# A change to a kernel

A Trainium2 kernel in raw Bass. Each change is traced through the code before it is run; then its result is given, and at the end why.

## The inputs

From the reference program:

~~~python
kernel_name = 'mk_adaln_d1_jaxref_r4_5ee368'
~~~

The reference program's inputs, by name, type and shape:

~~~text
L0_attn_x: float32 [4, 512, 512]
L0_attn_wq: float32 [512, 3072]
L0_attn_wkv_a: float32 [512, 192]
L0_attn_wkv_b: float32 [128, 4096]
L0_attn_wo: float32 [2048, 512]
L0_ffn_wa: float32 [512, 16]
L0_ffn_rg: float32 [16, 512, 256]
L0_ffn_rgb: float32 [16, 256]
L0_ffn_rw1: float32 [16, 512, 256]
L0_ffn_rb1: float32 [16, 256]
L0_ffn_rw2: float32 [16, 256, 512]
L0_ffn_rb2: float32 [16, 512]
L0_ffn_sg: float32 [2, 512, 256]
L0_ffn_sgb: float32 [2, 256]
L0_ffn_sw1: float32 [2, 512, 256]
L0_ffn_sb1: float32 [2, 256]
L0_ffn_sw2: float32 [2, 256, 512]
L0_ffn_sb2: float32 [2, 512]
L0_c: float32 [4, 512]
L0_wmod: float32 [512, 3072]
~~~

## The kernel

This version passes the check below. Parts that the changes do not touch are left out, as marked.

~~~python
from contextlib import ExitStack
import numpy as np
import concourse.bass as bass
from concourse import mybir
ALU = mybir.AluOpType
ACT = mybir.ActivationFunctionType
AX = mybir.AxisListType
F32 = mybir.dt.float32
F32R = mybir.dt.float32r
BF16 = mybir.dt.bfloat16
I32 = mybir.dt.int32
U32 = mybir.dt.uint32
B, S, D = 4, 512, 512
H, NOPE, ROPE, VD, LORA = 16, 128, 64, 128, 128
E, SH, F = 16, 2, 256
P = 128
DC = D // P
FC = F // P
TB = S // P
# ... lines 20 to 27 left out
NBLK = (B * S * TOP - E) // PB + E
NE = E + SH
VECS = 6
class Chain:
    def __init__(self, eng, sem, base=0):
        self.eng, self.sem, self.base, self.n = eng, sem, base, 0
    def after(self, ins):
        ins.then_inc(self.sem, 1)
# ... lines 36 to 39 left out
class Kernel:
    def __init__(self, nc, ctx, ins, out):
        self.nc, self.ctx, self.out = nc, ctx, out
        self.ins = ins
# ... lines 44 to 51 left out
        self.qpe_d = d("qpe_d", [B, H * HALF // P, P, P // HALF, S], F32)
        self.mhl_d = d("mhl_d", [H // 2, P, 2, 2, D], F32)
        self.w1s_d = d("w1s_d", [NE, P, DC, 2, 2 * F], F32)
        self.w2s_d = d("w2s_d", [NE, P, FC, 2, D], F32)
# ... lines 56 to 61 stand in the diff
    def sb(self, name, shape, dt, ctx=None):
        return (ctx or self.ctx).enter_context(self.nc.sbuf_tensor(name, shape, dt))
    def ps(self, name, shape, dt, ctx):
        return ctx.enter_context(self.nc.psum_tensor(name, shape, dt))
    def sem(self, name):
        self.sems.append(self.nc.alloc_semaphore(name=name))
        return self.sems[-1]
# ... lines 69 to 73 left out
def split3(nc, out, pairs):
    last = None
    for n, (sh, sl, mh, ml) in enumerate(pairs):
# ... lines 77 to 80 left out
class Front:
    def __init__(self, K, ctx):
        sb = lambda n, s, d: K.sb(n, s, d, ctx)
# ... lines 84 to 89 left out
        self.half = sb("f_half", [P, TB], F32)
# ... lines 91 to 93 left out
    def stats(self, nc, dve, b, x, seen):
# ... lines 95 to 100 left out
        dve.sem_inc(self.step_v, 1)
# ... lines 102 to 105 left out
        nc.vector.tensor_scalar(self.ve[:, :], self.mv[:, :, 1], EPS, None, ALU.add).then_inc(self.var_ok, 1)
    def norm(self, nc, dve, b, x):
        dve.wait_ge(self.rstd_ok, b + 1)
        for t in range(TB):
            m = nc.vector.tensor_scalar(x[:, t], x[:, t], self.mv[:, t, 0:1], self.rs[:, t:t + 1], ALU.subtract, ALU.mult)
        m.then_inc(self.x_n, 1)
    def rstd(self, nc, pool, b):
        pool.wait_ge(self.var_ok, b + 1)
        nc.gpsimd.tensor_tensor(self.rs[:, :], self.ve[:, :], self.half[:, :], ALU.pow).then_inc(self.rstd_ok, 1)
class Batch:
# ... lines 116 to 128 left out
        self.K = K
    def load_w(self, sp, g, u):
        sp.dma_start(self.wqk[:, u].rearrange("p s c n -> p (s c n)").bitcast(F32),
                     self.K.wqk_d[bass.ds(g % H, 1)].rearrange("a p s c n -> p (a s c n)")).then_inc(self.w_in[u], 16)
# ... lines 133 to 135 left out
    def raw(self, sp, b, e, q, shared):
# ... lines 137 to 140 left out
        ins = self.K.ins
        for n, src in enumerate((ins["L0_ffn_" + g_][one, row, :], ins["L0_ffn_" + w_][one, row, :],
                                 ins["L0_ffn_" + d_][one, f_, o:o + D // 2])):
            sp.dma_start(self.rw[:, b, n * F:(n + 1) * F], src.rearrange("a p f -> (a p) f")).then_inc(self.raw_in[b], 16)
# ... lines 145 to 153 left out
        sb = lambda n, s, d: K.sb(n, s, d, ctx)
# ... lines 155 to 166 left out
def stage_front(K, N, X, A, W, modcol):
# ... lines 168 to 180 left out
    with ExitStack() as ctx:
        sb = lambda n, s, d: K.sb(n, s, d, ctx)
# ... lines 183 to 224 left out
        def sync(sp):
            def load_x(b):
                sp.dma_start(xs[b % 2][:, :, :], K.ins["L0_attn_x"][batch(b)].rearrange("(t p) n -> p t n", p=P)).then_inc(X.x_in[b % 2], 16)
            def load(h):
# ... lines 229 to 231 left out
                sp.dma_start(W.wkv[:, u], K.ins["L0_attn_wkv_b"][:, h * KVD:(h + 1) * KVD]).then_inc(in_s[u], 16)
                sp.dma_start(W.wo[:, u], K.ins["L0_attn_wo"][h * VD:(h + 1) * VD, :]).then_inc(in_s[u], 16)
# ... lines 234 to 269 left out
            sp.dma_start(K.ident[:, :], K.ins["c_const"][0]).then_inc(const_in, 16)
            sp.dma_start(cs, K.ins["L0_c"]).then_inc(c_in, 16)
            load_x(0)
            load_mod(0)
            sp.dma_start(wcst[:, :, :], K.ins["L0_attn_wkv_a"].rearrange("(c p) n -> p c n", p=P)).then_inc(wc_in, 16)
# ... lines 275 to 279 left out
            sp.dma_start(maskf, K.ins["c_const"][1]).then_inc(mask_in, 16)
            load_x(1)
            load(1)
            sp.dma_start(N.rows[:, :, :], K.ins["c_rope"].rearrange("a p n -> p a n")).then_inc(t_in, 16)
# ... lines 284 to 327 left out
        def gpsimd(pool):
            def add(b, g):
                pool.wait_ge(q_rd, b * NG + g + 3)
                nc.gpsimd.tensor_tensor(qr[:, g % 2, 0], qc[:, 0, 0], qc[:, 1, 1], ALU.subtract)
                nc.gpsimd.tensor_tensor(qr[:, g % 2, 1], qc[:, 0, 1], qc[:, 1, 0], ALU.add).then_inc(rot, 1)
            def q_low(b, g):
                pool.wait_ge(q_hi, b * NG + g + 1)
                nc.gpsimd.tensor_tensor(qs[:, g % 2, 1::2], qr[:, g % 2], qs[:, g % 2, 0::2].bitcast(F32),
                                        ALU.subtract).then_inc(q_lo, 1)
            nc.gpsimd.memset(X.half[:, :], -0.5).then_inc(X.pch, 1)
# ... lines 338 to 350 left out
        def scalar(act):
# ... lines 352 to 359 left out
            def q_high(b, g):
                act.wait_ge(rot, b * NG + g + 2)
                act.wait_ge(out_q[g % 2], (b * 2 + g // 2) * 16 + 16)
                nc.scalar.activation(qs[:, g % 2, 0::2], qr[:, g % 2], ACT.Copy).then_inc(q_hi, 1)
            def take(h):
                act.wait_ge(tr, h + 1)
                nc.scalar.activation(W.wqT[:, :], pw, ACT.Copy).then_inc(ev, 1)
                nc.scalar.activation(W.kvT[:, :], pm[:, 0:KVD], ACT.Copy).then_inc(ev, 1)
            def high(h):
# ... lines 369 to 372 left out
                nc.scalar.activation(W.hl[:, u, 0], pw, ACT.Copy).then_inc(s_hi, 1)
                nc.scalar.activation(W.ml[:, u, 0], pm, ACT.Copy).then_inc(s_hi, 1)
            def latents(b):
# ... lines 376 to 378 left out
                nc.scalar.activation(ck(b, 0)[:, 0], pc[:, 0], ACT.Copy).then_inc(c_hi, 1)
            def rope_key(b):
                act.wait_ge(k_rot, b + 1)
                nc.scalar.activation(ck(b, 1)[:, 0], kr, ACT.Copy).then_inc(k_hi, 1)
            def turned(b):
# ... lines 384 to 386 left out
                nc.scalar.activation(cr(b)[:, :, 0], pc[:, 0].rearrange("p (t n) -> p t n", t=TB), ACT.Copy).then_inc(r_hi, 1)
            for u in range(2):
                act.sem_inc(out_h[u], 16)
                act.sem_inc(out_q[u], 16)
            act.sem_inc(out_k, KST)
            act.sem_inc(out_c, 16)
# ... lines 393 to 395 left out
            nc.scalar.activation(wc[:, :, 0, 0:P], wcst[:, :, 0:LORA], ACT.Copy).then_inc(w_hi, 1)
            for e in range(2):
                part = wcst[:, :, LORA + e:NC:2]
                for i in range(2):
                    o = P + (e * 2 + i) * HALF
                    nc.scalar.activation(wc[:, :, 0, o:o + HALF], part, ACT.Copy).then_inc(w_hi, 1)
# ... lines 402 to 408 left out
            for c in range(DC):
                for e in range(2):
                    nc.scalar.activation(wpe[:, c, 0, :, e].rearrange("p g (h r) -> p g h r", r=HALF),
                                         wst[:, c, e::2].rearrange("p (g h r) -> p g h r", h=GH, r=HALF),
                                         ACT.Copy).then_inc(w_hi, 1)
# ... lines 414 to 433 left out
        def last_query(act):
            act.wait_ge(rot, B * NG + 1)
            act.wait_ge(out_q[1], B * NG // 2 * 16)
            nc.scalar.activation(qs[:, 1, 0::2], qr[:, 1], ACT.Copy).then_inc(q_hi, 1)
        def vector(dve):
# ... lines 439 to 446 left out
            def h_whole_low(b, c):
                v = b % 2
                dve.wait_ge(h_hi, b * DC + c + 1)
                nc.vector.tensor_scalar(hf[:, c % 2], px[:, c % 2], mc[:, v, 1, c:c + 1], mc[:, v, 0, c:c + 1],
                                        ALU.mult, ALU.add).then_inc(h_full, 1)
                dve.wait_ge(h_full, b * DC + c + 1)
                nc.vector.tensor_tensor(hT[v][:, c, 1], hf[:, c % 2], hT[v][:, c, 0].bitcast(F32), ALU.subtract).then_inc(h_lo, 1)
            def low(h):
                u = h % 2
                dve.wait_ge(s_hi, 2 * h + 1)
                nc.vector.tensor_tensor(W.hl[:, u, 1], pw, W.hl[:, u, 0].bitcast(F32), ALU.subtract).then_inc(s_lo, 1)
                dve.wait_ge(s_hi, 2 * h + 2)
                nc.vector.tensor_tensor(W.ml[:, u, 1], pm, W.ml[:, u, 0].bitcast(F32), ALU.subtract).then_inc(s_lo, 1)
            def mod_row(v):
# ... lines 461 to 464 left out
                if v == 4:
                    nc.vector.tensor_scalar(m, pr, 1.0, None, ALU.add).then_inc(mod_ev, 1)
# ... lines 467 to 475 left out
                dve.sem_inc(mod_ok, 1)
            def latents(b):
                dve.wait_ge(c_hi, b + 1)
                nc.vector.tensor_tensor(ck(b, 0)[:, 1], pc[:, 0], ck(b, 0)[:, 0].bitcast(F32), ALU.subtract).then_inc(c_lo, 1)
            def rope_key(b):
# ... lines 481 to 486 left out
                nc.vector.tensor_tensor(kr, qc[:, 0, 0], qc[:, 1, 0], ALU.add).then_inc(k_rot, 1)
            def rope_key_low(b):
                dve.wait_ge(k_hi, b + 1)
                nc.vector.tensor_tensor(ck(b, 1)[:, 1], kr, ck(b, 1)[:, 0].bitcast(F32), ALU.subtract).then_inc(k_lo, 1)
            def turned(b):
                dve.wait_ge(r_hi, b + 1)
                nc.vector.tensor_tensor(cr(b)[:, :, 1], pc[:, 0].rearrange("p (t n) -> p t n", t=TB),
                                        cr(b)[:, :, 0].bitcast(F32), ALU.subtract).then_inc(r_lo, 1)
# ... lines 495 to 670 left out
class SecondNorm:
    def __init__(self, K, ctx):
        self.K = K
        sb = lambda n, s, d: K.sb(n, s, d, ctx)
# ... lines 675 to 678 left out
        self.rows = sb("n_rows", [P, 4, D], F32)
# ... lines 680 to 684 left out
        self.half = sb("n_half", [P, TB], F32)
# ... lines 686 to 690 left out
    def prepare(self, pool):
        nc, ins = self.K.nc, self.K.ins["L0_ffn_sb2"]
# ... lines 693 to 701 left out
        K = self.K
# ... lines 703 to 705 left out
    def steps(self, pool, b, n, base, freed=None, ready=None):
        K, nc, tt = self.K, self.K.nc, self.K.nc.gpsimd.tensor_tensor
# ... lines 708 to 710 left out
        def tiles(out, a, b_, op, sem):
            for i in range(0, TB, size):
                ins = tt(out[:, i:i + size], a[:, i:i + size], b_(i), op)
# ... lines 714 to 748 left out
    def stats(self, dve, n, fresh=True):
# ... lines 750 to 754 left out
        dve.sem_inc(self.step, 1)
# ... lines 756 to 758 left out
        nc.vector.tensor_scalar(self.ve[:, :], self.mv[:, :, 1], EPS, None, ALU.add).then_inc(self.var_ok, 1)
def stage_attention(K, N, X, A, front, rotated, mask_z):
# ... lines 761 to 768 left out
    with ExitStack() as ctx:
        sb = lambda n, s, d: K.sb(n, s, d, ctx)
# ... lines 771 to 845 left out
        with nc.Block() as block:
            @block.sync
            def _(sp):
# ... lines 849 to 851 left out
                def load_m(n, v):
                    sp.dma_start(mh[:, v].rearrange("p u s n -> p (u s n)").bitcast(F32),
                                 K.mhl_d[bass.ds(n % PAIRS, 1)].rearrange("a p u s n -> (a p) (u s n)")).then_inc(mh_in[v], 16)
                def keep(b, e, q):
                    one, o = bass.ds(e, 1), q % 2 * (D // 2)
                    sp.dma_start(K.w1s_d[one, :, q].rearrange("a p s f -> (a p) s f"),
                                 ws[:, b, :, 0:2 * F].bitcast(F32)).then_inc(ws_out[b], 16)
                    sp.dma_start(K.w2s_d[one, :, q // 2, :, o:o + D // 2].rearrange("a p s n -> (a p) s n"),
                                 ws[:, b, :, 2 * F:CW].bitcast(F32)).then_inc(ws_out[b], 16)
# ... lines 861 to 910 left out
            def _(pool):
# ... lines 912 to 930 left out
                pool.sem_inc(landed_h, 1)
                pool.wait_ge(b_in[1], 32)
                pool.sem_inc(landed, 1)
# ... lines 934 to 938 left out
                for b in range(1, B):
# ... lines 940 to 946 left out
                    pool.sem_inc(landed_c, 1)
                    if b + 1 < B:
                        pool.wait_ge(h_in[(b + 1) % 2], 16 * (b // 2 + 1))
                        pool.sem_inc(landed_h, 1)
                        pool.wait_ge(b_in[(b + 1) % 2], 32 * (b // 2 + 1))
                        pool.sem_inc(landed, 1)
# ... lines 953 to 961 left out
            def _(act):
# ... lines 963 to 967 left out
                def shares(g):
                    act.wait_ge(rc, g + 1)
                    for i in range(TB):
                        nc.scalar.activation(pr[i], pr[i], ACT.Copy, scale=rinv[:, i:i + 1]).then_inc(nr, 1)
                def q_high(g):
                    act.wait_ge(qp, g + 1)
                    nc.scalar.activation(qT[:, 0], psX[:, :], ACT.Copy, scale=SCALE).then_inc(q_hi, 1)
                def o_high(g, n, s, fresh):
# ... lines 976 to 978 left out
                    nc.scalar.activation(oT[:, s, 0], psY[:, :], ACT.Copy).then_inc(o_hi, 1)
                def p_high(g):
                    for k, (src, dst, _) in enumerate(groups):
                        act.wait_ge(pt, g * 3 + k + 1)
                        nc.scalar.activation(pT[:, 0, dst], src, ACT.Copy).then_inc(p_hi, 1)
                def split_high(b, i):
                    act.wait_ge(raw_in[b], (i // 2) * 48 + 48)
                    act.wait_ge(ws_out[b], (i // 2) * 32 + 32)
                    nc.scalar.activation(ws[:, b, 0], rw[:, b], ACT.Copy).then_inc(sp_hi, 1)
# ... lines 988 to 1006 left out
                for b in range(2):
                    act.sem_inc(ws_out[b], 32)
# ... lines 1009 to 1013 left out
            def _(dve):
                front_vector(dve)
                for landed_ in (landed_h, landed, landed_c):
                    dve.sem_inc(landed_, 1)
                for credit in (o_lo, p_lo):
                    dve.sem_inc(credit, 1)
                dve.sem_inc(ac, TB)
                for s in range(2):
                    nc.vector.memset(pT[:, s, ZERO:ZERO + P].bitcast(U32), 0).then_inc(zero, 1)
                dve.wait_ge(mask_z, 2)
                def softmax(g, between):
                    for i in range(TB):
                        dve.wait_ge(sc, g * 4 + max(i + 1, 2))
                        dve.sem_inc(step_d, 1)
# ... lines 1028 to 1034 left out
                def q_low(g):
                    dve.wait_ge(q_hi, g + 1)
                    nc.vector.scalar_tensor_tensor(out=qT[:, 1], in0=psX[:, :], scalar=SCALE, in1=qT[:, 0].bitcast(F32),
                                                   op0=ALU.mult, op1=ALU.subtract).then_inc(q_lo, 1)
                def o_low(g, s):
                    dve.wait_ge(o_hi, g + 1)
                    nc.vector.tensor_tensor(oT[:, s, 1], psY[:, :], oT[:, s, 0].bitcast(F32), ALU.subtract).then_inc(o_lo, 1)
                def p_low(g):
                    for k, (src, dst, _) in enumerate(groups):
                        dve.wait_ge(p_hi, g * 3 + k + 1)
                        nc.vector.tensor_tensor(pT[:, 1, dst], src, pT[:, 0, dst].bitcast(F32), ALU.subtract).then_inc(p_lo, 1)
                def split_low(b, i):
                    dve.wait_ge(sp_hi, i + 1)
                    nc.vector.tensor_tensor(ws[:, b, 1], rw[:, b], ws[:, b, 0].bitcast(F32), ALU.subtract).then_inc(sp_lo, 1)
                def add_out(n, t, src=psZ[:, :]):
# ... lines 1050 to 1053 left out
                    nc.vector.tensor_tensor(acc[:, t], src, acc[:, t], ALU.add).then_inc(ac, 1)
# ... lines 1055 to 1082 left out
            def _(pe):
# ... lines 1084 to 1151 left out
                pe.sem_inc(ot, 1)
# ... lines 1153 to 1156 left out
                for i, (n, t) in enumerate(rest):
                    output(n, n % 2, t, ends[i % 2], 1 if i else 0)
def stage_ffn(K, N):
    nc = K.nc
    NU = SH * FC
    LAST = B - 1
    RS = 3
    XS = 4
# ... lines 1165 to 1167 left out
    with ExitStack() as ctx:
        sb = lambda n, s, d, c=ctx: K.sb(n, s, d, c)
        w1 = sb("s_w1", [P, SH, DC, 2, 2 * F], F32R)
# ... lines 1171 to 1177 left out
        gbr = sb("s_gb", [P, D], F32)
        with ExitStack() as own:
            lt = sb("s_lt", [2 * E, S], F32, own)
        oh = sb("s_oh", [P, XS, P], F32R)
        with ExitStack() as own:
            hx = sb("s_hx", [P, 2, TB, D], F32, own)
# ... lines 1184 to 1190 stand in the diff
        waf = sb("s_waf", [P, DC, E], F32)
        wa = sb("s_wa", [P, DC, P], F32R)
        two = sb("s_two", [2 * E, E], F32)
        wt = sb("s_wt", [P, TOP, NT], F32)
        pos = sb("s_pos", [P, TOP, NT], I32)
        be1, slot = sb("s_be1", [P, NBLK], I32), sb("s_slot", [P, NBLK], I32)
# ... lines 1197 to 1201 left out
        m1, m2, mt = sb("s_m1", [P, NT], F32), sb("s_m2", [P, NT], F32), sb("s_mt", [P, NT], F32)
        cnti = sb("s_cnti", [P, 2, E], I32)
        nb, first, base = sb("s_nb", [P, E], F32), sb("s_first", [P, E], F32), sb("s_base", [P, E], F32)
        bef = sb("s_bef", [P, 2, NBLK], F32)
# ... lines 1206 to 1212 stand in the diff
        af, oh1, oh2, t1, rank = (wide(n) for n in range(5))
        tt = free[:, 5 * NT * E:5 * NT * E + E * E].rearrange("p (e f) -> p e f", f=E)
        cmp = free[:, 0:NBLK * E].rearrange("p (k e) -> p k e", e=E)
        yo = N.t[:, 0:2]
        y2 = N.t[:, 3].rearrange("p (u f) -> p u f", u=2)
        rev = small[:, 0:E]
        before = small[:, E:E + E * E].rearrange("p (e f) -> p e f", f=E)
        blk = small[:, E + E * E:E + E * E + NBLK]
        gb4 = N.h
        total = [N.rows, N.t, N.acc, N.x]
        turns = [*range(2 * TB, LAST * TB), *range(2 * TB), *range(LAST * TB, NT)]
        AHEAD = 3
        pg = K.ps("s_pg", [P, 2, 2, S], F32, ctx)
        po = K.ps("s_po", [P, 2, D], F32, ctx)
# ... lines 1227 to 1229 left out
        py = pl[:, 0:FC * PB]
        pgf = pg[:, :, :, :].rearrange("p a b n -> p (a b) n")
        sem = lambda n: K.sem("s_" + n)
        many = lambda n, c: [K.sem(f"s_{n}{i}") for i in range(c)]
        hx_in, sw1_in, sw2_in, wa_in = many("hx_in", 2), many("sw1_in", SH), many("sw2_in", SH), sem("wa_in")
        gb_in, bt_in, bt_out, c_in, br_in = sem("gb_in"), sem("bt_in"), sem("bt_out"), sem("c_in"), sem("br_in")
# ... lines 1236 to 1240 left out
        sh_o, so_ok, base_ok = sem("sh_o"), sem("so_ok"), sem("base_ok")
        dch, sig, mb_ok, ranks, zero = sem("dch"), sem("sig"), sem("mb_ok"), sem("ranks"), sem("zero")
        pos_ok, tab_ok = sem("pos_ok"), sem("tab_ok")
        xs_out = many("xs_out", B)
        pre1_in, pre2_in, rw1_in, rw2_in = many("pre1_in", RS), many("pre2_in", RS), many("rw1_in", RS), many("rw2_in", RS)
        landed1, landed2 = sem("landed1"), sem("landed2")
# ... lines 1247 to 1253 stand in the diff
        N.sems("s_")
        turn = lambda c, b: b * DC + c
        spot = lambda c, b: po[:, 1] if b and c % 2 else (px[:, :] if b else pgf[:, c])
        def blocks(eng, step):
# ... lines 1258 to 1266 left out
        def left(j, u, n):
            return not isinstance(j, int) or j * XS + u + n < NBLK
# ... lines 1269 to 1273 left out
        with nc.Block() as block:
            @block.sync
            def _(sp):
                def rows(b, s):
# ... lines 1278 to 1284 left out
                                     K.w2s_d[e].rearrange("p f s n -> p (f s n)")).then_inc(s2, 16)
                def sums(b):
                    sp.dma_start(bt[:, :, :], K.base_d[b].rearrange("t p n -> p t n")).then_inc(bt_in, 16)
                def gbs(b):
                    sp.dma_start(gbr[:, :], K.mod_d[b:b + 1, 5 * D:6 * D].broadcast_to([P, D])).then_inc(gb_in, 16)
# ... lines 1290 to 1295 stand in the diff
                sp.dma_start(waf[:, :, :], K.ins["L0_ffn_wa"].rearrange("(c p) e -> p c e", p=P)).then_inc(wa_in, 16)
                sp.dma_start(bst[0:SH], K.ins["L0_ffn_sgb"]).then_inc(wa_in, 16)
                sp.dma_start(bst[SH:2 * SH], K.ins["L0_ffn_sb1"]).then_inc(wa_in, 16)
                weights(w1[:, 0], None, E, sw1_in[0], None)
                rows(1, 1)
                sp.wait_ge(x_t, DC)
                rows(2, 0)
# ... lines 1303 to 1308 left out
                sp.wait_ge(up, NU)
                weights(ring1[:, 0], ring2[:, 0], 0, pre1_in[0], pre2_in[0])
                sp.wait_ge(base3, 1)
                sp.dma_start(small, K.ins["c_small"].broadcast_to([P, NS])).then_inc(c_in, 16)
# ... lines 1313 to 1321 stand in the diff
                sums(1)
                sp.wait_ge(up, 2 * NU)
                weights(ring1[:, 1], None, 1, pre1_in[1], None)
                sp.wait_ge(xs_out[2], 16 * TB * TOP)
                rows(0, 0)
# ... lines 1327 to 1330 left out
                sp.wait_ge(up, 3 * NU)
                weights(ring1[:, 2], None, 2, pre1_in[2], None)
                for b in range(B):
                    sp.wait_ge(xs_out[b], 16 * TB * TOP)
# ... lines 1335 to 1340 stand in the diff
                for b in range(B):
                    sp.dma_start(gb4[:, b], K.mod_d[b:b + 1, 5 * D:6 * D].broadcast_to([P, D])).then_inc(g4_in, 16)
# ... lines 1343 to 1348 stand in the diff
                def step(j, u):
                    k = j * XS + u
                    if left(j, u, XS):
                        sp.wait_ge(tr, k + 1)
# ... lines 1353 to 1358 stand in the diff
                store(NBLK - 1, (NBLK - 1) % 2)
                sp.wait_ge(tr, NBLK)
                load_sum(0)
                for v in range(2):
# ... lines 1363 to 1365 left out
                for i, t in enumerate(turns):
# ... lines 1367 to 1371 left out
            def _(pool):
                N.chain = Chain(pool, N.pch)
                nc.gpsimd.memset(ones[:, :], 1.0).then_inc(zero, 1)
                N.steps(pool, LAST, 0, N.x[:, :, :], acc_free, h3_ok)
                pool.sem_inc(base3, 1)
                def spread(b, src):
                    for t in range(TB):
                        for k in range(TOP):
                            n = b * TB + t
                            pool.indirect_dma_start(out=K.xs_d, out_offset=bass.IndirectOffsetOnAxis(ap=pos[:, k, n:n + 1], axis=0),
# ... lines 1382 to 1387 left out
                spread(LAST, N.h)
                pool.wait_ge(hx_in[0], 48)
                spread(0, hx[:, 0])
                for e in range(RS):
                    pool.wait_ge(pre1_in[e], 16)
                    pool.sem_inc(landed1, 1)
                    pool.wait_ge(pre2_in[e], 16)
                    pool.sem_inc(landed2, 1)
                pool.wait_ge(tab_ok, 1)
                def expert(e, i, s):
                    pool.wait_ge(oo, pool.value_load(lead[0:1, bass.ds(e - 2, 1)], min_val=1, max_val=NBLK))
                    pool.sem_inc(step_p, 1)
                    pool.dma_start(ring1[:, s].rearrange("p c s n -> p (c s n)").bitcast(F32),
                                   K.w1s_d[bass.ds(e, 1)].rearrange("a p c s n -> (a p) (c s n)")).then_inc(rw1_in[s], 16)
                    pool.dma_start(ring2[:, s].rearrange("p f s n -> p (f s n)").bitcast(F32),
                                   K.w2s_d[bass.ds(e, 1)].rearrange("a p f s n -> (a p) (f s n)")).then_inc(rw2_in[s], 16)
                    pool.wait_ge(rw1_in[s], i * 16)
                    pool.sem_inc(landed1, 1)
                    pool.wait_ge(rw2_in[s], i * 16)
                    pool.sem_inc(landed2, 1)
# ... lines 1408 to 1425 left out
            def _(act):
                def h_high(b, c):
                    act.wait_ge(x_t, turn(c, b) + 1)
                    nc.scalar.activation(hT[:, b, c, 0], spot(c, b), ACT.Copy).then_inc(h_hi, 1)
                def logits(b):
                    act.wait_ge(lg, b + 1)
                    src = px if b == LAST else po[:, 0]
                    nc.scalar.activation(lt[:, :], src[0:2 * E, :], ACT.Copy).then_inc(lt_ok, 1)
                def gelu(b, m):
# ... lines 1435 to 1438 left out
                    elif b:
                        act.wait_ge(base_ok, b * TB - 1 + m)
                    nc.scalar.activation(ys[:, m % 2], pg[:, m % 2, 0], ACT.Gelu, bias=bT[:, m % FC, m // FC:m // FC + 1]).then_inc(ge, 1)
                def y_high(b, m):
                    act.wait_ge(y_ok, b * NU + m + 1)
                    nc.scalar.activation(yT[:, m, 0], ys[:, m % 2], ACT.Copy).then_inc(y_hi, 1)
# ... lines 1445 to 1448 left out
                nc.scalar.activation(wa[:, :, 0:E], waf[:, :, :], ACT.Copy).then_inc(wa_hi, 1)
# ... lines 1450 to 1462 left out
                h_high(LAST, 0)
                h_high(LAST, 1)
                logits(2)
                y_high(0, 3)
                h_high(LAST, 2)
                h_high(LAST, 3)
                logits(LAST)
# ... lines 1470 to 1477 left out
                    y_high(2, m)
                def one_hot(k, u):
                    nc.scalar.activation(oh[:, u], sel[:, bass.ds(k, 1)].broadcast_to([P, P]), ACT.Copy).then_inc(oh_ok, 1)
                def x_high(k, u):
# ... lines 1482 to 1491 stand in the diff
                x_high(0, 0)
                def step(j, u):
                    k = j * XS + u
                    if left(j, u, 1):
                        if past(j, u, 1):
                            act.wait_ge(fo, k)
                        x_high(k + 1, u + 1)
                    if past(j, u, 2):
# ... lines 1500 to 1506 stand in the diff
                        act.wait_ge(bs_ok, 1)
                    nc.scalar.activation(eT[:, u % 2, 0], py.rearrange("p (f n) -> p f n", f=FC), ACT.Copy).then_inc(e_hi, 1)
                blocks(act, step)
                def scaled(i):
                    t = turns[i]
# ... lines 1512 to 1514 left out
                    nc.scalar.activation(at[:, i % NA], got[:, i % (RS * XS) * TOP], ACT.Copy, scale=wt[:, 0, t:t + 1]).then_inc(a_ok, 1)
                act.wait_ge(oo, NBLK)
                for m in range(NU):
                    gelu(LAST, m)
                    y_high(LAST, m)
# ... lines 1520 to 1524 left out
            def _(dve):
                over = lambda a: a.unsqueeze(2).broadcast_to([P, NT, E])
                under = lambda a: a.unsqueeze(1).broadcast_to([P, NT, E])
                tt_, v = nc.vector.tensor_tensor, nc.vector
                ch = Chain(dve, dch)
                def h_low(b, c):
                    dve.wait_ge(h_hi, turn(c, b) + 1)
                    tt_(hT[:, b, c, 1], spot(c, b), hT[:, b, c, 0].bitcast(F32), ALU.subtract).then_inc(h_lo, 1)
                def times(b, m):
# ... lines 1534 to 1536 left out
                    v.scalar_tensor_tensor(out=ys[:, m % 2], in0=pg[:, m % 2, 1], scalar=bT[:, m % FC, SH + m // FC:SH + m // FC + 1],
                                           in1=ys[:, m % 2], op0=ALU.add, op1=ALU.mult).then_inc(y_ok, 1)
                def y_low(b, m):
                    dve.wait_ge(y_hi, b * NU + m + 1)
                    tt_(yT[:, m, 1], ys[:, m % 2], yT[:, m, 0].bitcast(F32), ALU.subtract).then_inc(y_lo, 1)
                def update(b, t):
                    n = b * TB + t
                    dst, gb = (bt[:, t], gbr[:, :]) if b < LAST else (N.x[:, t], gb4[:, b])
                    if t == 0:
                        if b < LAST:
# ... lines 1547 to 1551 left out
                    tt_(ys[:, t % 2], po[:, t % 2], gb, ALU.mult).then_inc(so_ok, 1)
                    dve.wait_ge(so_ok, n + 1)
                    tt_(dst, dst, ys[:, t % 2], ALU.add).then_inc(base_ok, 1)
                def best(m, hot):
# ... lines 1556 to 1568 left out
                    else:
                        tt_(mb[:, :, :], oh1, oh2, ALU.add).then_inc(mb_ok, 1)
# ... lines 1571 to 1579 left out
                def places():
# ... lines 1581 to 1584 left out
                    dve.sem_inc(pos_ok, 1)
# ... lines 1586 to 1594 left out
                def tables():
# ... lines 1596 to 1601 left out
                    ch.after(v.tensor_scalar(row[:, 1:2], row[:, 0:1], -32.0, None, ALU.add))
# ... lines 1603 to 1605 left out
                    dve.sem_inc(tab_ok, 1)
                v.memset(wa[:, :, 2 * E:P].bitcast(U32), 0).then_inc(wa_zero, 1)
                tt_(two[:, :], K.ident[0:2 * E, 0:E], K.ident[0:2 * E, E:2 * E], ALU.add)
# ... lines 1609 to 1611 left out
                tt_(wa[:, :, E:2 * E], waf[:, :, :], wa[:, :, 0:E].bitcast(F32), ALU.subtract).then_inc(wa_ok, 1)
                dve.wait_ge(bias_t, 1)
                v.tensor_copy(bT[:, :, :], po[:, 0, 0:FC * 2 * SH].rearrange("p (f a) -> p f a", f=FC)).then_inc(bias_ok, 1)
# ... lines 1615 to 1625 left out
                h_low(LAST, 0)
                h_low(LAST, 1)
                times(0, 3)
                y_low(0, 3)
                h_low(LAST, 2)
                h_low(LAST, 3)
# ... lines 1632 to 1647 left out
                for t in range(TB):
                    update(1, t)
                for m in range(NU):
                    times(2, m)
# ... lines 1652 to 1658 stand in the diff
                        ALU.subtract).then_inc(x_lo, 1)
                def rows(k, j, u):
                    dve.wait_ge(oo, k + 1)
                    dve.wait_ge(y_out[u % 2], j)
                    v.tensor_copy(yo[:, u % 2], po[:, u % 2]).then_inc(yo_ok, 1)
                for t in range(TB):
# ... lines 1665 to 1672 stand in the diff
                    dve.sem_inc(y_out[u], 16)
                def step(j, u):
# ... lines 1675 to 1680 stand in the diff
                        rows(k - 1, (j * 2 + (u - 1) // 2) * 16 + 16, u + 1)
                    dve.wait_ge(e_hi, k + 1)
                    tt_(eT[:, u % 2, 1], py.rearrange("p (f n) -> p f n", f=FC), eT[:, u % 2, 0].bitcast(F32),
                        ALU.subtract).then_inc(e_lo, 1)
                blocks(dve, step)
                rows(NBLK - 1, (NBLK - 1) // 2 * 16 + 16, NBLK - 1)
                done = [0]
                def combine(its):
                    n = done[0]
                    for i in its:
                        t = turns[i]
                        dve.wait_ge(a_ok, i + 1)
                        v.scalar_tensor_tensor(out=at[:, i % NA], in0=got[:, i % (RS * XS) * TOP + 1], scalar=wt[:, 1, t:t + 1],
                                               in1=at[:, i % NA], op0=ALU.mult, op1=ALU.add).then_inc(cch, 1)
                    for k, i in enumerate(its):
                        dve.wait_ge(cch, n + k + 1)
                        tt_(at[:, i % NA], at[:, i % NA], gb4[:, turns[i] // TB], ALU.mult).then_inc(cch, 1)
                    for k, i in enumerate(its):
                        b, t = turns[i] // TB, turns[i] % TB
                        dve.wait_ge(cch, n + len(its) + k + 1)
                        if b < LAST - 1:
                            dve.wait_ge(s_in[b], 16)
                        tt_(at[:, i % NA], at[:, i % NA], total[b][:, t], ALU.add).then_inc(o_ok, 1)
                    done[0] = n + 2 * len(its)
                dve.wait_ge(g4_in, 16 * B)
                for m in range(NU):
                    times(LAST, m)
                    y_low(LAST, m)
                    combine(tiles_m[m])
                for t in range(TB):
                    update(LAST, t)
# ... lines 1712 to 1714 left out
            def _(pe):
                def x_trans(b, c):
# ... lines 1717 to 1719 left out
                    src = N.h if b == LAST else hx[:, b % 2]
# ... lines 1721 to 1723 left out
                def router(b):
# ... lines 1725 to 1727 left out
                    dst = px[:, :] if b == LAST else po[:, 0]
# ... lines 1729 to 1738 left out
                def first_(b, m, a, done):
# ... lines 1740 to 1748 left out
                    split3(nc, pg[:, m % 2, a], [(w1[:, e, c, 0, o], w1[:, e, c, 1, o], hT[:, b, c, 0], hT[:, b, c, 1])
                                                 for c in range(DC)]).then_inc(done, 1)
# ... lines 1751 to 1816 left out
                x_trans(LAST, 0)
                x_trans(LAST, 1)
                router(2)
                first_(0, 3, 1, up)
                x_trans(LAST, 2)
                x_trans(LAST, 3)
                by_token(2)
                second(0, 0)
                router(LAST)
                second(0, 1)
                by_token(LAST)
# ... lines 1828 to 1847 left out
                def expert(k):
                    return pe.value_load(be1[0:1, bass.ds(k, 1)], min_val=1, max_val=E)
                def place(k):
                    return pe.value_load(slot[0:1, bass.ds(k, 1)], min_val=0, max_val=RS - 1)
                def gated(k, u, e, s):
                    ahead = None
                    pe.wait_ge(landed1, e)
                    pe.wait_ge(x_lo, k + 1)
                    w = lambda c, i: ring1[:, bass.ds(s, 1), c, i].rearrange("p a n -> p (a n)")
# ... lines 1857 to 1869 stand in the diff
                    pe.wait_ge(e_lo, k + 1)
                    w = lambda f, i: ring2[:, bass.ds(s, 1), f, i].rearrange("p a n -> p (a n)")
                    for f in range(FC):
# ... lines 1873 to 1879 stand in the diff
                        trans(k + 1, (k + 1) // XS, (k + 1) % XS)
                    ahead = gated(k, u, e, s)
                    if k >= 3:
                        pe.wait_ge(yo_ok, k - 2)
# ... lines 1884 to 1886 left out
                    for f in range(FC):
                        m = nc.tensor.transpose(py[:, f * PB:(f + 1) * PB], y2[:, u % 2, f * P:(f + 1) * P], K.ident[:, :])
# ... lines 1889 to 1896 left out
                pe.wait_ge(bs_ok, 1)
                pe.wait_ge(y_ok, LAST * NU)
                pe.wait_ge(so_ok, LAST * TB)
                pe.sem_inc(step_e, 1)
# ... lines 1901 to 1906 left out
                for m in range(NU):
                    first_(LAST, m, 0, gate)
                    first_(LAST, m, 1, up)
                first_two(LAST)
                second(LAST, 2)
                second(LAST, 3)
def program(nc, ins, out):
    with ExitStack() as ctx:
        K = Kernel(nc, ctx, ins, out)
        K_N = ExitStack()
        with K_N:
            N = SecondNorm(K, K_N)
            modcol = N.b2[:, 0:B * 2 * DC].rearrange("p (b v c) -> p b v c", b=B, v=2)
            with ExitStack() as att:
                X = Front(K, att)
                with ExitStack() as own:
                    W = Weights(K, own)
# ... lines 1924 to 1943 left out
def kernel(**inputs):
# ... lines 1945 to 1947 left out
    arrays, ins = {}, {}
    for name, a in [(n, inputs[n]) for n in _INS] + list(constants().items()):
        a = np.ascontiguousarray(a)
        arrays[f"in_{name}"] = a
        ins[name] = nc.dram_tensor(f"in_{name}", a.shape, mybir.dt.from_np(a.dtype), kind="ExternalInput").ap()
# ... lines 1953 to 1956 left out
~~~

## The check

Each version is built for the chip and then run in the instruction-level simulator with its race detector on. The run must end, and the outputs must be finite and agree with the reference within bounds. A version can fail by a data race, a semaphore race, a deadlock, NaN or inf, wrong values, a read of memory that it has not written, or a refusal by the build. The simulator fills memory that was never written with NaN and refuses most reads of bytes that still belong to an earlier tile.

## Change 1, to the kernel above

~~~diff
--- before.py
+++ after.py
@@ -56,6 +56,7 @@
         self.base_d = d("base_d", [B, TB, P, D], F32)
         self.sum_d = d("sum_d", [B, TB, P, D], F32)
         self.h2_d = d("h2_d", [B * S, D], F32)
+        self.b1_d = d("b1_d", [E, 2 * F], F32)
         self.xs_d = d("xs_d", [NBLK * PB, D], F32)
         self.y_d = d("y_d", [NBLK * PB, D], F32)
         self.ident = self.sb("ident", [P, P], F32)
@@ -1184,7 +1185,8 @@
         with ExitStack() as own:
             xT = sb("s_xT", [P, 2, 2, DC, PB], F32R, own)
             eT = sb("s_eT", [P, 2, 2, FC, PB], F32R, own)
-            bs = sb("s_bs", [P, 2, 2 * F], F32R, own)
+            bs = sb("s_bs", [P, D], F32R, own)
+            own_b = sb("s_b1", [P, 2 * F], F32, own)
         at = sb("s_at", [P, NA, D], F32)
         bst = lt[0:2 * SH, 0:F]
         bT = sb("s_bT", [P, FC, 2 * SH], F32)
@@ -1206,7 +1208,8 @@
         bt = N.acc
         small = N.rows[:, 0, 0:NS]
         trif = N.rows[:, 1, 0:P]
-        braw = N.rows[0:48, 2:4]
+        braw = N.rows[0:48, 2]
+        b1 = [own_b[:, :], gbr[:, :]]
         xg = N.rows
         free = N.t[:, :, :].rearrange("p t n -> p (t n)")
         wide = lambda n: free[:, n * NT * E:(n + 1) * NT * E].rearrange("p (t e) -> p t e", e=E)
@@ -1247,7 +1250,8 @@
         x_in, tr, x_hi, x_lo = many("x_in", XS), sem("tr"), sem("x_hi"), sem("x_lo")
         bs_zero, bs_hi, bs_ok, oh_ok = sem("bs_zero"), sem("bs_hi"), sem("bs_ok"), sem("oh_ok")
         fo, eg, em, et, e_hi, e_lo = sem("fo"), sem("eg"), sem("em"), sem("et"), sem("e_hi"), sem("e_lo")
-        step_e, step_p = sem("step_e"), sem("step_p")
+        step_e, step_p, step_b = sem("step_e"), sem("step_p"), sem("step_b")
+        b1_out, b1_in, bg_ok, bu_ok = sem("b1_out"), many("b1_in", 2), sem("bg_ok"), sem("bu_ok")
         oo, yo_ok, y_out = sem("oo"), sem("yo_ok"), many("y_out", 2)
         r_in, s_in, g4_in = many("r_in", NT), many("s_in", LAST - 1), sem("g4_in")
         a_ok, cch, o_ok, o_out = sem("a_ok"), sem("cch"), sem("o_ok"), many("o_out", NA)
@@ -1290,6 +1294,9 @@
                 def keep(b):
                     sp.wait_ge(base_ok, b * TB + TB)
                     sp.dma_start(K.sum_d[b].rearrange("t p n -> p t n"), bt[:, :, :]).then_inc(bt_out, 16)
+                def load_b(k, v):
+                    e = sp.value_load(be1[0:1, bass.ds(k, 1)], min_val=1, max_val=E)
+                    sp.dma_start(b1[v], K.b1_d[bass.ds(e - 1, 1)].broadcast_to([P, 2 * F])).then_inc(b1_in[v], 16)
                 def load_x(k, u):
                     sp.dma_start(xg[:, u], K.xs_d[bass.ds(k * PB, PB), :]).then_inc(x_in[u], 16)
                 rows(0, 0)
@@ -1313,9 +1320,9 @@
                 sp.dma_start(row[:, 0:1], K.ins["c_row"]).then_inc(c_in, 16)
                 sp.dma_start(trif, K.ins["c_const"][2]).then_inc(c_in, 16)
                 for p in (0, 32):
-                    for n, (name, o) in enumerate((("rgb", 0), ("rb1", F))):
-                        sp.dma_start(braw[p:p + E, 0, o:o + F], K.ins["L0_ffn_" + name]).then_inc(br_in, 16)
-                    sp.dma_start(braw[p:p + E, 1], K.ins["L0_ffn_rb2"]).then_inc(br_in, 16)
+                    sp.dma_start(braw[p:p + E], K.ins["L0_ffn_rb2"]).then_inc(br_in, 16)
+                for name, o in (("rgb", 0), ("rb1", F)):
+                    sp.dma_start(K.b1_d[:, o:o + F], K.ins["L0_ffn_" + name]).then_inc(b1_out, 16)
                 keep(0)
                 gbs(1)
                 sp.wait_ge(bt_out, 16)
@@ -1335,6 +1342,9 @@
                 sp.wait_ge(tab_ok, 1)
                 load_x(0, 0)
                 load_x(1, 1)
+                sp.wait_ge(b1_out, 32)
+                sp.sem_inc(step_b, 1)
+                load_b(0, 0)
                 sp.wait_ge(bs_ok, 1)
                 load_x(2, 2)
                 load_x(3, 3)
@@ -1343,6 +1353,8 @@
                 sp.wait_ge(sh_o, LAST * TB)
                 for e in (1, 2):
                     weights(None, ring2[:, e], e, None, pre2_in[e])
+                sp.wait_ge(base_ok, LAST * TB)
+                load_b(1, 1)
                 def store(k, v):
                     sp.wait_ge(yo_ok, k + 1)
                     sp.dma_start(K.y_d[bass.ds(k * PB, PB), :], yo[:, v]).then_inc(y_out[v], 16)
@@ -1353,6 +1365,10 @@
                         load_x(k + XS, u)
                     if past(j, u, 1):
                         store(k - 1, (u + 1) % 2)
+                    if left(j, u, 2):
+                        sp.wait_ge(bu_ok, k + 1)
+                        sp.sem_inc(step_b, 1)
+                        load_b(k + 2, u % 2)
                 blocks(sp, step)
                 def load_sum(b):
                     sp.dma_start(total[b][:, :, :], K.sum_d[b].rearrange("t p n -> p t n")).then_inc(s_in[b], 16)
@@ -1482,10 +1498,9 @@
                     act.wait_ge(tr, k + 1)
                     nc.scalar.activation(xT[:, u % 2, 0], px[:, :].rearrange("p (c n) -> p c n", c=DC), ACT.Copy).then_inc(x_hi, 1)
                 act.wait_ge(bs_zero, 1)
-                act.wait_ge(br_in, 96)
+                act.wait_ge(br_in, 32)
                 nc.scalar.activation(bs[0:E], braw[0:E], ACT.Copy)
-                nc.scalar.activation(eT[32:32 + E].rearrange("p u s f n -> p (u s f n)"), braw[32:32 + E].rearrange("p a n -> p (a n)"),
-                                     ACT.Copy).then_inc(bs_hi, 1)
+                nc.scalar.activation(eT[32:32 + E, 0].rearrange("p s f n -> p (s f n)"), braw[32:32 + E], ACT.Copy).then_inc(bs_hi, 1)
                 act.wait_ge(tab_ok, 1)
                 one_hot(0, 0)
                 one_hot(1, 1)
@@ -1500,7 +1515,7 @@
                         act.wait_ge(oo, k - 1)
                     if left(j, u, 2):
                         one_hot(k + 2, (u + 2) % XS)
-                    act.wait_ge(fo, k + 1)
+                    act.wait_ge(bg_ok, k + 1)
                     nc.scalar.activation(y2[:, u % 2], pg[:, u % 2, 0, 0:F], ACT.Gelu).then_inc(eg, 1)
                     act.wait_ge(et, k + 1)
                     if not past(j, u, 1):
@@ -1652,7 +1667,7 @@
                     y_low(2, m)
                 for b in range(B):
                     dve.wait_ge(xs_out[b], 16 * TB * TOP)
-                v.memset(bs[:, :, :].bitcast(U32), 0).then_inc(bs_zero, 1)
+                v.memset(bs[:, :].bitcast(U32), 0).then_inc(bs_zero, 1)
                 def x_low(k, u):
                     dve.wait_ge(x_hi, k + 1)
                     tt_(xT[:, u % 2, 1], px[:, :].rearrange("p (c n) -> p c n", c=DC), xT[:, u % 2, 0].bitcast(F32),
@@ -1665,8 +1680,8 @@
                     update(2, t)
                     if t == 0:
                         dve.wait_ge(bs_hi, 1)
-                        tt_(bs[32:32 + E].rearrange("p a n -> p (a n)"), braw[32:32 + E].rearrange("p a n -> p (a n)"),
-                            eT[32:32 + E].rearrange("p u s f n -> p (u s f n)").bitcast(F32), ALU.subtract).then_inc(bs_ok, 1)
+                        tt_(bs[32:32 + E], braw[32:32 + E], eT[32:32 + E, 0].rearrange("p s f n -> p (s f n)").bitcast(F32),
+                            ALU.subtract).then_inc(bs_ok, 1)
                     if t == 2:
                         x_low(0, 0)
                 for u in range(2):
@@ -1675,6 +1690,12 @@
                     k = j * XS + u
                     if left(j, u, 1):
                         x_low(k + 1, u + 1)
+                    dve.wait_ge(fo, k + 1)
+                    dve.wait_ge(b1_in[u % 2], j * 32 + (u // 2) * 16 + 16)
+                    for o, done in ((0, bg_ok), (F, bu_ok)):
+                        h = pg[:, u % 2, 0, o:o + F]
+                        tt_(h, h, b1[u % 2][:, o:o + F], ALU.add).then_inc(done, 1)
+                    dve.wait_ge(bu_ok, k + 1)
                     dve.wait_ge(eg, k + 1)
                     tt_(y2[:, u % 2], pg[:, u % 2, 0, F:2 * F], y2[:, u % 2], ALU.mult).then_inc(em, 1)
                     if past(j, u, 1):
@@ -1857,13 +1878,12 @@
                     for c in range(DC):
                         nc.tensor.matmul(pg[:, u % 2, 0], xT[:, u % 2, 0, c], w(c, 0), start=c == 0, stop=False)
                         nc.tensor.matmul(pg[:, u % 2, 0], xT[:, u % 2, 0, c], w(c, 1), start=False, stop=False)
-                        nc.tensor.matmul(pg[:, u % 2, 0], xT[:, u % 2, 1, c], w(c, 0), start=False, stop=False)
+                        m = nc.tensor.matmul(pg[:, u % 2, 0], xT[:, u % 2, 1, c], w(c, 0), start=False, stop=c == DC - 1)
                         if c == 1 and k + 1 < NBLK:
                             ahead = expert(k + 1)
                         elif c == 2 and k + 1 < NBLK:
                             ahead = (ahead, place(k + 1))
-                    pe.wait_ge(oh_ok, k + 1)
-                    nc.tensor.matmul(pg[:, u % 2, 0], oh[:, u], bs[:, 0], start=False, stop=True).then_inc(fo, 1)
+                    m.then_inc(fo, 1)
                     return ahead
                 def out(k, u, e, s):
                     pe.wait_ge(landed2, e)
@@ -1873,7 +1893,8 @@
                         nc.tensor.matmul(po[:, u % 2], eT[:, u % 2, 0, f], w(f, 0), start=f == 0, stop=False)
                         nc.tensor.matmul(po[:, u % 2], eT[:, u % 2, 0, f], w(f, 1), start=False, stop=False)
                         nc.tensor.matmul(po[:, u % 2], eT[:, u % 2, 1, f], w(f, 0), start=False, stop=False)
-                    nc.tensor.matmul(po[:, u % 2], oh[:, u], bs[:, 1], start=False, stop=True).then_inc(oo, 1)
+                    pe.wait_ge(oh_ok, k + 1)
+                    nc.tensor.matmul(po[:, u % 2], oh[:, u], bs[:, :], start=False, stop=True).then_inc(oo, 1)
                 def step(k, e, s, old):
                     j, u = k // XS, k % XS
                     if k + 1 < NBLK:
~~~

### Trace

1. Hunks in order.
- 56: adds DRAM `b1_d` [E, 2F].
- 1184: `bs` shrinks to [P, D]; `own_b` [P, 2F] F32 is added.
- 1206: `braw` becomes `N.rows[0:48, 2]`; `b1 = [own_b, gbr]`.
- 1247: semaphores `step_b`, `b1_out`, `b1_in` x2, `bg_ok`, `bu_ok`.
- 1290, 1335, 1343, 1353: `load_b` on the sync queue, before and inside the loop.
- 1313: `rb2` twice to `braw`; `rgb`, `rb1` to `b1_d`.
- 1482, 1665: the high/low split of `bs` through `eT[32:32+E, 0]`.
- 1500: the Gelu waits on `bg_ok` instead of `fo`.
- 1652: memset of the narrower `bs`.
- 1675: the vector engine adds the bias into `pg[:, u % 2, 0]` in two halves.
- 1857: the bias matmul leaves `gated`; `fo` goes on the last product.
- 1873: the `oh_ok` wait moves to `out`.

2. Space. `bs` was 2*512*4 = 4096 B. It is now 2048 B, plus 2048 B for `own_b`. The total is unchanged. With 128-row blocks, `xT` 8192 + `eT` 4096 + `bs` 2048 + `own_b` 2048 = 16384 B, the size of `hx` (2*4*512*4), whose freed place they take.

3. May `own_b` land on live `hx` data? `load_b(0, 0)` follows `sp.wait_ge(xs_out[b], 16 * TB * TOP)` for every b, so the scatters have read `hx`. The tensor-engine reads of `hx` precede the `up` value 3*NU that the sync queue awaited. That place is free. `at` reuses it later; `oo` at NBLK implies every `em`, and so every read of the bias.

4. Is `gbr` still in use at `load_b(1, 1)`? Its readers are `update(b, t)` with b < LAST, 12 in all. `sp.wait_ge(base_ok, LAST * TB)` is 12, and each `base_ok` add waits for its `so_ok`. The last batch uses `gb4`. Closed by that wait.

5. `b1_d`: two DMAs of 16 give `b1_out` = 32, awaited before the first `load_b`. `be1` holds 1..E (`min_val=1, max_val=E`), so row `e - 1` is in range. The sync queue has waited for `tab_ok`; the lines of `tables` that write `be1` are left out.

6. Bias counts. Block k = 4j+u uses buffer u%2 for the (k//2+1)th time: 16*(2j + u//2 + 1) = 32j + 16(u//2) + 16, exactly the wait. k=0: 16; k=2: 32; k=7 (j=1, u=3): 64. Refill k+2 waits for `bu_ok` k+1, after both adds of block k, so only one DMA is in flight per semaphore. The last refills are limited by `left(j, u, 2)`.

7. `braw`: two DMAs make `br_in` 32, matching. `eT[32:32+E, 0]` holds 2*FC*PB = 512 elements, equal to D. All three operands of the subtraction start at partition 32. `bs` is zeroed first (`bs_zero`). `load_x(2, 2)` into rows 2 still follows `bs_ok`. The values are right.

8. Deadlock? In block k the tensor engine runs `trans(k + 1)` and `gated(k)`, giving `fo` = k+1. The vector engine has done `x_low(k + 1)`, adds, and gives `bg_ok` k+1; the scalar engine gives `eg`; the vector engine gives `em`. The sync queue waits for `bu_ok` k+1 only after `store(k - 1)`, which needs `rows(k - 1)`, whose `oo` = k depends on no later bias load. No cycle shows.

9. Is the accumulation closed? `stop=c == DC - 1` falls on the third product of c=3, and `m.then_inc(fo, 1)` attaches to it, the last product that `m` names. The vector add starts after `fo` k+1, so it does not meet the tensor writes. Rewriting the bank at k+2 comes after the transposes of `y2` for blocks k and k+1; their wait lines are left out.

10. The two adds in the bank. `pg` is [P, 2, 2, S] F32, S=512, so `pg[:, v, 0]` is 2048 B, one whole bank. For k=0: add 1 reads and writes columns 0..255 of bank (0,0) and raises `bg_ok` to 1. The loop then issues add 2 on columns 256..511 of the same bank with no wait between. Meanwhile `act.wait_ge(bg_ok, k + 1)` passes and the Gelu reads `pg[:, 0, 0, 0:F]`, the same bank on the same 128 partitions.

11. Does any line order add 2 against the Gelu? The Gelu waits for `bg_ok` (add 1 only), not `bu_ok`. Add 2 waits for neither `eg` nor anything after add 1. `dve.wait_ge(bu_ok, k + 1)` and `dve.wait_ge(eg, k + 1)` both stand after add 2, so they protect only the multiply. The columns are disjoint, but the Trainium skill (PSUM — Partial Sum Buffer) states that the conflict is per bank and 32-partition quadrant, at disjoint columns too, and that two engines there at once raise an error. Before the change the Gelu read this bank alone: the multiply waited for `eg`.

12. Could timing keep them apart? Add 2 is ready when add 1 is issued and the Gelu is released at add 1's completion, so the two naturally overlap. For k=1 it is bank (1,0), and so on for every block. The kernel's `gelu` and `times` operands lie in separate banks `pg[:, m % 2, 0]` and `[.., 1]`.

13. Weighing. Loads, counts, aliases and arithmetic close. The unordered pair in step 11 occurs in every block from the first, and nothing fails earlier. The forecast is a PSUM bank conflict between the vector engine's second-half add and the scalar engine's Gelu; the remaining doubt is whether the detector counts disjoint columns.

Verdict before the run: it fails with a data race (chance of passing: 14 in 100).

### Result

The version failed with a data race.

~~~text
PsumBankConflict: PSUM bank conflict (core 0): Activation READ(s_pg) and the earlier DVE WRITE(s_pg) both use PSUM bank 0, partitions 0-31, and nothing orders them: the earlier instruction is DVE instruction #1462 and engine Activation is only synchronized with DVE instructions through #1461.
Prior Instruction I-10660 : DVE TensorTensor out=[dt.float32@s_pg_set+256:[[2048, 128], [1, 256]]] in=[dt.float32@s_pg_set+256:[[2048, 128], [1, 256]], dt.float32@s_b1_set+256:[[512, 128], [1, 256]]] op=AluOpType.add  update:S[s_bu_ok]++1
Current Instruction I-10166 : ACT Activation wait:S[s_bg_ok]>=1 out=[dt.float32@n_t_set+1536:[[2048, 128], [1, 256]]] in=[dt.float32@s_pg_set:[[2048, 128], [1, 256]], 0, 1, 0] func=ActivationFunctionType.Gelu  update:S[s_eg]++1
~~~

## Trying a fix

Step 11 found it. I-10660 is block 0's second add, DVE #1462, raising `bu_ok`; Gelu I-10166 waits only for `bg_ok` >= 1, hence #1461. The Gelu must also wait for `bu_ok`; delaying add 2 until `eg` would close it too, but needs another wait.

~~~diff
--- before.py
+++ after.py
@@ -1517,4 +1517,5 @@
                         one_hot(k + 2, (u + 2) % XS)
                     act.wait_ge(bg_ok, k + 1)
+                    act.wait_ge(bu_ok, k + 1)
                     nc.scalar.activation(y2[:, u % 2], pg[:, u % 2, 0, 0:F], ACT.Gelu).then_inc(eg, 1)
                     act.wait_ge(et, k + 1)
~~~

Each block's Gelu now follows both adds, and the multiply still follows `eg`, so the two engines take turns in the bank. No cycle arises: the adds need `fo`, `b1_in` and `x_low(k + 1)`, whose `x_high` stands before the Gelu. No count or space changes. The remaining risk is a later fault hidden by the first, such as bias reloads or the reuse of `own_b`'s place; the printed waits seem to cover both. Chance of passing: 86 in 100.

The patched version passed the check.

The run confirms that `bu_ok` before the Gelu cures the conflict and that nothing else fails the check; the patched version was not run on a chip. It gives up the overlap of the Gelu with the second add, so `bg_ok` no longer releases anything early. The cause's "but needs another wait" is false: moving the existing `dve.wait_ge(eg, k + 1)` above the second add would do.

## Why change 1 failed

The Trainium skill's PSUM page sets the rule: bank and 32-partition quadrant decide, not columns. Before the change `fo` closed the tensor writes ahead of the Gelu, and `eg` held the vector engine's only access, the multiply, until after it. A chip would be exposed too (not run): the page reports status 1004 and mostly wrong data for a colliding reader, and the second add reads the bank as well as the Gelu.

The trace in hindsight. The forecast was right. Steps 10 and 11 decided it, and both hold. Recounted against the code: 16384 B for the overlay, `b1_in` at 32j + 16(u//2) + 16 (64 for k = 7), `br_in` at 32, `base_ok` at 12, 512 elements in the `eT` slice. Step 3 on the tensor reads of `hx`, step 5 on `be1` and step 9 on the rewriting of the bank rest on left-out lines; the patched version agrees with them in the simulator only. The doubt in step 13, whether disjoint columns count, is settled by the message: they do.

To carry over. When one PSUM operation is split in halves with a semaphore each, check whether the consumer released by the first half touches the same bank and quadrant on another engine while the second half is still unordered with it; disjoint columns do not help.
